# A change to a kernel

A Trainium2 kernel in raw Bass. Each change is traced through the code before it is run; then its result is given, and at the end why.

## The inputs

From the reference program:

~~~python
kernel_name = 'mk_adaln_d2_jaxref_r8_111f4b'
~~~

The reference program's inputs, by name, type and shape:

~~~text
L0_attn_x: float32 [8, 512, 128]
L0_attn_w_qkv: float32 [128, 384]
L0_attn_b_qkv: float32 [384]
L0_attn_w_proj: float32 [128, 128]
L0_attn_b_proj: float32 [128]
L0_ffn_W1: float32 [8, 256, 128]
L0_ffn_b1: float32 [8, 256]
L0_ffn_W2: float32 [8, 128, 256]
L0_ffn_b2: float32 [8, 128]
L0_ffn_Wg: float32 [8, 128]
L0_ffn_bg: float32 [8]
L0_c: float32 [8, 128]
L0_wmod: float32 [128, 768]
L1_attn_Wq: float32 [128, 768]
L1_attn_Wk: float32 [128, 768]
L1_attn_Wv: float32 [128, 1536]
L1_attn_Wg: float32 [128, 1536]
L1_attn_Wo: float32 [1536, 128]
L1_attn_conv_q: float32 [768, 4]
L1_attn_conv_k: float32 [768, 4]
L1_attn_conv_v: float32 [1536, 4]
L1_attn_Wgk: float32 [128, 12]
L1_attn_Wb: float32 [128, 12]
L1_attn_b_b: float32 [12]
L1_attn_A_log: float32 [12]
L1_attn_dt_bias: float32 [12]
L1_attn_g_norm_weight: float32 [128]
L1_ffn_router_w: float32 [128, 8]
L1_ffn_w1: float32 [128, 512]
L1_ffn_b1: float32 [512]
L1_ffn_w2: float32 [512, 128]
L1_ffn_b2: float32 [128]
L1_c: float32 [8, 128]
L1_wmod: float32 [128, 768]
~~~

## The kernel

This version passes the check below. Parts that the changes do not touch are left out, as marked.

~~~python
from contextlib import ExitStack
import concourse.bass as bass
from concourse import mybir
F32 = mybir.dt.float32
BF16 = mybir.dt.bfloat16
U32 = mybir.dt.uint32
ALU = mybir.AluOpType
ACT = mybir.ActivationFunctionType
AX = mybir.AxisListType
P = 128
MASKED = -1.0e30
ENTER, LEAVE = (0, 3), 4
# ... lines 13 to 19 stand in the diff
    "top_d": 1, "top_e": 1, "comb_ready": 1, "ct_ps": 1, "ct_sb": 1, "b2_ps": 1, "hid_ps": 16, "hid_sb": 16,
    "moe_ps": 8, "moe_acc": 8, "gb_ps": 1, "gb_z": 1, "gb_e": 1, "gk_ready": 1, "z_ps": 24, "tap0": 24, "taps": 24, "taps_added": 24,
# ... lines 22 to 28 stand in the diff
    "wo_done": 4, "rt_ps": 1, "rt_d": 1, "rt_e": 1, "rt_ready": 1, "f_ps": 4, "f_sb": 4, "f2_ps": 1,
}
def at(b, signal, k, ahead=0):
    return b * IN_ROW[signal.name] + ahead * IN_ROW[signal.name] + k
def wide(ap, shape):
    return ap.unsqueeze(len(ap.shape)).to_broadcast(shape)
def adaln_two_layers(nc, L0_attn_x, L0_attn_w_qkv, L0_attn_b_qkv, L0_attn_w_proj, L0_attn_b_proj, L0_ffn_W1, L0_ffn_b1,
                     L0_ffn_W2, L0_ffn_b2, L0_ffn_Wg, L0_ffn_bg, L0_c, L0_wmod, L1_attn_Wq, L1_attn_Wk, L1_attn_Wv,
                     L1_attn_Wg, L1_attn_Wo, L1_attn_conv_q, L1_attn_conv_k, L1_attn_conv_v, L1_attn_Wgk, L1_attn_Wb,
                     L1_attn_b_b, L1_attn_A_log, L1_attn_dt_bias, L1_attn_g_norm_weight, L1_ffn_router_w, L1_ffn_w1,
                     L1_ffn_b1, L1_ffn_w2, L1_ffn_b2, L1_c, L1_wmod, out):
    NB, T, D = L0_attn_x.shape
    NT = T // P
    HA, DA = 16, 8
    SA = DA ** -0.5
    PARTS = 3
# ... lines 45 to 47 left out
    HD, DK, DV = 12, 64, 128
    NP = HD // 2
    NG, GH = 3, 4
    NL, LH = 2, 6
    L_16, L_SB, L_PS = 3 * NL, 5 * NL, 8 * NL
    HS = [slice(0, 8, 2), slice(1, 8, 2), slice(8, 12)]
    BEFORE = [2, 2, 3]
# ... lines 55 to 61 left out
    with ExitStack() as ctx:
# ... lines 63 to 67 left out
        PS = [banks[:, 512 * i:512 * (i + 1)] for i in range(8)]
        def sig(name):
            return ctx.enter_context(nc.semaphore(name))
# ... lines 71 to 77 left out
        mask_q = sb("mask_q", [P, GH, P], BF16)
        mask_k = sb("mask_k", [P, GH, P], BF16)
# ... lines 80 to 140 left out
        pt = pt_a.rearrange("p (i h w) -> p i h w", i=2, h=HD)
# ... lines 142 to 145 left out
        rb, qse, dl, ob = heads(rb_a), heads(qse_a), heads(dl_a), heads(ob_a)
# ... lines 147 to 164 left out
        beta = sb("beta", [P, NT, HD])
        dec = sb("dec", [P, NT, 2, HD])
        neg_dec = sb("neg_dec", [P, NT, HD])
        dec_end = sb("dec_end", [P, NT, NP])
        ssq = sb("ssq", [P, NT, 2 * HD])
# ... lines 170 to 214 left out
        x_in, w_in, wc_in, gates_in = sig("x_in"), sig("w_in"), sig("wc_in"), sig("gates_in")
        v_pads = sig("v_pads")
        b2_gated, bp_gated, x_biased, lg_go = sig("b2_gated"), sig("bp_gated"), sig("x_biased"), sig("lg_go")
        xin_free, x_done, out_sent = sig("xin_free"), sig("x_done"), sig("out_sent")
        ln_var, ln_rstd, ln_xn, ln_ps, h_ready = [sig(n) for n in ("ln_var", "ln_rstd", "ln_xn", "ln_ps", "h_ready")]
        dve_step, act_step = sig("dve_step"), sig("act_step")
        qk_ps, qk_f, qk_parts, rest_made, v_ps, v_ready = [sig(n) for n in (
            "qk_ps", "qk_f", "qk_parts", "rest_made", "v_ps", "v_ready")]
        stacks_in = [sig("stacks_in_low"), sig("stacks_in_high")]
        parts_out = [sig("parts_out_q"), sig("parts_out_k")]
        s_ps, s_max, m_parts, m_ps, m_sb, m_out = [sig(n) for n in (
            "s_ps", "s_max", "m_parts", "m_ps", "m_sb", "m_out")]
        m_in = [sig("m_in_0"), sig("m_in_1")]
        st_ps, p_ready, pv_ps, y_sb, yt_ps, y_norm, y2_ps, y2_sb, proj_ps = [sig(n) for n in (
            "st_ps", "p_ready", "pv_ps", "y_sb", "yt_ps", "y_norm", "y2_ps", "y2_sb", "proj_ps")]
        lg_ps, top_d, top_e, comb_ready, ct_ps, ct_sb, b2_ps, hid_ps, hid_sb, moe_ps, moe_acc = [sig(n) for n in (
            "lg_ps", "top_d", "top_e", "comb_ready", "ct_ps", "ct_sb", "b2_ps", "hid_ps", "hid_sb", "moe_ps", "moe_acc")]
        gb_ps, gb_z, gb_e, gk_ready = [sig(n) for n in ("gb_ps", "gb_z", "gb_e", "gk_ready")]
        z_ps, tap0, taps, taps_added, qkv_t, vt_ps, v_tok = [sig(n) for n in (
            "z_ps", "tap0", "taps", "taps_added", "qkv_t", "vt_ps", "v_tok")]
        gm_ready, small_ps, kt_ps, qt_ps, dec_ready, k_sq, q_sq = [sig(n) for n in (
            "gm_ready", "small_ps", "kt_ps", "qt_ps", "dec_ready", "k_sq", "q_sq")]
        k_ss, q_ss, k_norm, q_norm, beta_ready, v_scaled, kd_ready = [sig(n) for n in (
            "k_ss", "q_ss", "k_norm", "q_norm", "beta_ready", "v_scaled", "kd_ready")]
# ... lines 239 to 244 stand in the diff
            "ks_ps", "r_ready", "qs_ps", "qse_ready", "yd_ps", "dl_ready", "pd_ps", "o_ready", "su_ps", "sd_ready", "s_ready")]
        gt_ps, gate_ready, osq_ready, ot_ready, of_ready, on_ready, og_ready, og_ps, ogt_ready, wo_ps, wo_done = [
            sig(n) for n in ("gt_ps", "gate_ready", "osq_ready", "ot_ready", "of_ready", "on_ready", "og_ready", "og_ps",
                             "ogt_ready", "wo_ps", "wo_done")]
        rt_ps, rt_d, rt_e, rt_ready, f_ps, f_sb, f2_ps = [sig(n) for n in (
            "rt_ps", "rt_d", "rt_e", "rt_ready", "f_ps", "f_sb", "f2_ps")]
        ln_bank = PS[0]
        qk_banks, v_bank = PS[0:2], PS[2]
        y2_bank, proj_bank = PS[4], PS[5]
        max_banks, y_bank, yt_bank = [PS[0], PS[7]], PS[5], PS[7]
        HALF = [(t, range(h, h + n)) for t, n in enumerate((8, 4, 2, 2)) for h in range(0, HG, n)]
        NU = len(HALF)
        UNITS = [(t, range(hs.start + HG * i, hs.stop + HG * i)) for i in range(2) for t, hs in HALF]
        def unit_banks(u):
            return [(1, 3), (3, 5)][u % 2] if u < NU else [(3, 5), (6, 8)][(u - NU) % 2]
        def unit_scores(u):
            t, hs = UNITS[u]
            a, z = unit_banks(u)
            per_bank = len(hs) // 2
# ... lines 264 to 289 left out
        low_banks, high_banks, ks_banks, su_banks = PS[0:3], PS[3:6], PS[5:8], PS[6:8]
# ... lines 291 to 301 left out
        for c in range(NT):
# ... lines 303 to 309 left out
            elif c:
# ... lines 311 to 391 left out
        def _(pe):
# ... lines 393 to 396 left out
            for i, (l, j) in enumerate([(l, j) for l in range(2) for j in (0, 1, 3, 4)]):
# ... lines 398 to 405 left out
            def transpose_norm(b, k):
                pe.wait_ge(ln_xn, at(b, ln_xn, k + 1))
                for t in range(NT):
                    last = tr(ln_bank[:, t * P:(t + 1) * P], xn[:, t, :], ident[:, :])
                last.then_inc(ln_ps, 1)
            def enter_norm(b, ahead):
                transpose_norm(b, ENTER[ahead])
            def enter_qkv(b, ahead):
                pe.wait_ge(h_ready, at(b, h_ready, ENTER[ahead] + 1))
# ... lines 415 to 421 left out
            def scores(b, ahead, u):
                t, hs = UNITS[u]
# ... lines 424 to 426 left out
                elif u == NU:
                    pe.wait_ge(stacks_in[1], at(b, stacks_in[1], 32, ahead))
                    pe.wait_ge(s_max, at(b, s_max, NU - 1, ahead))
                elif u != 1 and u != NU + 1:
                    pe.wait_ge(s_max, at(b, s_max, u - 1, ahead))
                e = (t + 1) * P
                per_bank = len(hs) // 2
                for i in range(2):
                    ps = PS[unit_banks(u)[0] + i][:, 0:per_bank * e].rearrange("p (h w) -> p h w", h=per_bank)
                    for j in range(per_bank):
                        h = hs[per_bank * i + j]
# ... lines 438 to 455 left out
            with pe.Fori(0, NB) as b:
                lowers = [0]
                def layer_norm(k):
# ... lines 459 to 462 left out
                    pe.wait_ge(h_ready, at(b, h_ready, k + 1))
# ... lines 464 to 469 left out
                def scores_t(h):
                    if h % HG == 0:
                        pe.wait_ge(m_in[h // HG], at(b, m_in[h // HG], 16))
                    for i, lot in enumerate(([0], [1], [2, 3])):
# ... lines 474 to 476 left out
                        elif h == HG:
                            pe.wait_ge(s_max, at(b, s_max, 2 * NU))
                        elif h:
# ... lines 480 to 599 left out
                def to_tokens(n):
# ... lines 601 to 605 left out
                    elif i >= 2:
# ... lines 607 to 610 left out
                def decays():
                    pe.wait_ge(gk_ready, at(b, gk_ready, 1))
                    steps_of = gk[:, :, :].rearrange("p c h -> p (c h)")
                    for k, mask in enumerate((upto, later, ones)):
# ... lines 615 to 617 left out
                def convolve(i):
                    tiles = lots(pe_stops)[i]
                    if i == 3:
                        pe.wait_ge(dt_ready, at(b, dt_ready, 2 * NG))
                    for n in range(tiles.start + (Z_LEAD if i else 0), min(tiles.stop + Z_LEAD, NCV)):
                        if n == Z_LEAD:
                            decays()
                        elif n == 2 * Z_LEAD:
# ... lines 626 to 639 left out
                def to_rows(c, first, done, banks):
                    for i, lot in enumerate((range(0, 4), range(4, NP))):
# ... lines 642 to 646 left out
                def keys(c):
                    if c == 0:
                        pe.wait_ge(qkv_t, at(b, qkv_t, NQK))
                    elif c == 1:
                        pe.wait_ge(pt_ready, at(b, pt_ready, NG))
# ... lines 652 to 655 left out
                    elif c > 2:
# ... lines 657 to 659 left out
                def queries(c):
                    if c == 1:
                        pe.wait_ge(pt_ready, at(b, pt_ready, NG))
                        keep_warm(5, 22)
                    to_rows(c, 0, qt_ps, q_banks(c))
                def mask(c):
                    pe.wait_ge(gm_ready, at(b, gm_ready, c + 1))
                    for g in range(NG):
                        if c == 0 and g == 0:
                            pe.wait_ge(dec_ready, at(b, dec_ready, 1))
                        elif c == 1 and g == 0:
                            pe.wait_ge(q_sq, at(b, q_sq, 2 * (c + 1)))
                        ps = l_banks(c)[g]
                        mm(ps[:, :], later[:, :], gm[:, GH * g:GH * (g + 1), :].rearrange("p h w -> p (h w)"), start=True, stop=False)
                        mm(ps[:, :], ident_bf[:, :], mask_k[:, :, :].rearrange("p h w -> p (h w)"), start=False, stop=True).then_inc(l_ps, 1)
                def key_row(g, j):
                    h = range(HD)[HS[g]][j]
                    return h, slice(DK * (h % 2), DK * (h % 2) + DK)
                def key_products(c, banks, with_first, done, ready):
                    sl = slice(c * P, (c + 1) * P)
                    for n, (g, j) in enumerate(BY_ROWS):
# ... lines 681 to 691 left out
                def gram(c):
                    if c == 0:
                        n = pe_stops[0] + Z_LEAD
                        pe.wait_ge(taps, at(b, taps, n - 2))
                        keep_warm(2 + n % 3, 20)
                    if c < 2:
                        pe.wait_ge(dt_ready, at(b, dt_ready, NG * (c + 1)))
                    else:
                        pe.wait_ge(o_ready, at(b, o_ready, NG * (c - 1)))
                    if c > 2:
                        pe.wait_ge(wo_done, at(b, wo_done, c - 2))
                    key_products(c, g_banks(c), NP, g_ps, lambda g: None)
                def attend(c):
                    def multiplied(g):
                        if c < 2:
                            pe.wait_ge(gd_ready, at(b, gd_ready, NG * c + g + 1))
                    key_products(c, qk2_banks(c), 0, qk2_ps, multiplied)
# ... lines 709 to 715 stand in the diff
                        pe.wait_ge(gd_ready, at(b, gd_ready, NG * (c + 2)))
                        pe.wait_ge(pt_ready, at(b, pt_ready, NG * (c + 2)))
                    else:
                        pe.wait_ge(o_ready, at(b, o_ready, NG * c))
                        pe.wait_ge(wo_done, at(b, wo_done, c - 1))
                    for s in range(8):
                        keep_warm(3, {3: 4, 4: 2, 6: 2}.get(s, 0))
                        for g in range(NL):
                            if s == 1:
                                pe.wait_ge(lv_16, at(b, lv_16, n16 + g + 1))
                            elif s == 3:
                                pe.wait_ge(lv_16, at(b, lv_16, n16 + 2 * NL + g + 1))
                            elif s == 4:
                                pe.wait_ge(lv_sb, at(b, lv_sb, nsb + g + 1))
                            elif s == 6:
                                pe.wait_ge(lv_sb, at(b, lv_sb, nsb + NL + g + 1))
                            elif s == 7:
# ... lines 733 to 736 left out
                            for j in range(LH):
# ... lines 738 to 745 left out
                                for q in (0, DK) if s != 4 else (0,):
                                    r = slice(q, q + DK)
                                    up, low = slice(q, q + 32), slice(q + 32, q + DK)
                                    if s == 0:
                                        out_at, lhs, rhs = ps[r, o:o + DK], bms[c % 2][r, h, r], t16[r, h, :]
                                    elif s == 1:
                                        out_at, lhs, rhs = ps[r, o:o + DK], ub[r, h, :], x16[r, h, :]
                                    elif s == 2:
                                        out_at, lhs, rhs = ps[r, o:o + DK], x16[r, h, :], ub[r, h, :]
                                    elif s == 3:
                                        out_at, lhs, rhs = ps[low, o:o + 32], bms[c % 2][up, h, low], tw[up, h, 0:32]
                                    elif s == 4:
# ... lines 758 to 761 left out
                            last.then_inc(lv_ps, 1)
                def gate_proj(c):
                    for g in range(NG):
                        if c + 2 < NT and g == 2:
                            pe.wait_ge(gd_ready, at(b, gd_ready, NG * (c + 3)))
                        elif c + 2 == NT and g == 2:
                            pe.wait_ge(o_ready, at(b, o_ready, NG * (c + 1)))
                        elif c + 1 == NT and g == 0:
                            pe.wait_ge(wo_done, at(b, wo_done, c - 1))
                        elif c + 1 == NT and g == 1:
# ... lines 772 to 774 left out
                def scan(c):
                    sl = slice(c * P, (c + 1) * P)
                    pe.wait_ge(s_ready, at(b, s_ready, 2 * c + 1))
                    if c + 1 == NT:
                        pe.wait_ge(h_ready, at(b, h_ready, ENTER[1] + 1))
# ... lines 780 to 784 left out
                    for name, done, banks in (("ks", ks_ps, ks_banks), ("qs", qs_ps, low_banks)):
                        if name == "qs" and c + 2 < NT:
                            pe.wait_ge(q_sq, at(b, q_sq, 2 * (c + 3)))
                            pe.wait_ge(dt_ready, at(b, dt_ready, NG * (c + 3)))
                        elif name == "qs" and c + 1 == NT:
                            pe.wait_ge(qk_f, at(b, qk_f, 2, 1))
                            pe.wait_ge(v_ready, at(b, v_ready, 1, 1))
                        for n, (g, j) in enumerate(BY_ROWS):
# ... lines 793 to 801 left out
                    for g in range(NG):
                        if g == 0 and c + 2 < NT:
                            pe.wait_ge(lv_sb, at(b, lv_sb, L_SB * (c + 1)))
                        if g == 0 and c == 0:
                            pe.wait_ge(x_zero, at(b, x_zero, 1))
                        pe.wait_ge(r_ready, at(b, r_ready, NG * c + g + 1))
                        ps = high_banks[g]
                        for j, h in enumerate(range(HD)[HS[g]]):
                            last = mm(ps[:, j * P:(j + 1) * P], xw[:, h, :], rb[:, h, :], start=True, stop=True)
                        last.then_inc(yd_ps, 1)
                    if c + 1 < NT:
                        pe.wait_ge(kd_ready, at(b, kd_ready, c + 1))
                        for i, lot in enumerate((range(0, 4), range(4, NP))):
                            pe.wait_ge(dl_ready, at(b, dl_ready, NG * c + (2 if i == 0 else 3)))
                            ps = su_banks[i]
                            for n in lot:
                                for s in range(2):
                                    last = mm(ps[DK * s:DK * (s + 1), n % 4 * DV:(n % 4 + 1) * DV], kd[:, c % 2, 2 * n + s, :],
                                              dl[:, 2 * n + s, :], start=True, stop=True)
                            last.then_inc(su_ps, 1)
                    for g in range(NG):
                        if c + 1 == NT:
                            pe.wait_ge(dl_ready, at(b, dl_ready, NG * c + g + 1))
                        pe.wait_ge(qse_ready, at(b, qse_ready, NG * c + g + 1))
                        ps = low_banks[g]
                        for j, h in enumerate(range(HD)[HS[g]]):
                            last = mm(ps[:, j * P:(j + 1) * P], pt[:, c % 2, h, :], dl[:, h, :], start=True, stop=True)
                        last.then_inc(pd_ps, 1)
                def project(c):
# ... lines 831 to 834 left out
                    for g in range(NG):
# ... lines 836 to 840 left out
                        for j in range(GH):
                            last = tr(ps[:, j * P:(j + 1) * P], og[:, GH * g + j, :], ident[:, :])
# ... lines 843 to 881 left out
        def _(dve):
            V = nc.vector
            pro = [0]
            def then(ins):
                pro[0] += 1
                ins.then_inc(dve_pro, 1)
# ... lines 888 to 917 left out
            def step():
                steps[0] += 1
                return at(row[0], dve_step, steps[0])
            def statistics(b, k, src):
# ... lines 922 to 932 left out
                V.tensor_tensor(mv[:, 1, :], mv[:, 1, :], mv[:, 2, :], ALU.add).then_inc(ln_var, 1)
            def normalise(b, k, src):
                dve.wait_ge(ln_rstd, at(b, ln_rstd, k + 1))
                for t in range(NT):
                    last = V.tensor_scalar(xn[:, t, :], src[:, t, :], mv[:, 0, t:t + 1], rstd[:, t:t + 1], ALU.subtract, ALU.mult)
                last.then_inc(ln_xn, 1)
            def modulate(b, k, dst, mod):
                dve.wait_ge(ln_ps, at(b, ln_ps, k + 1))
                V.tensor_scalar(dst, ln_bank[:, :], mod[:, 1:2], mod[:, 0:1], ALU.mult, ALU.add).then_inc(h_ready, 1)
# ... lines 942 to 954 left out
            def row_max(b, ahead, u):
                t, hs = UNITS[u]
                dve.wait_ge(s_ps, at(b, s_ps, u + 1, ahead))
                dst = mx[:, hs.start:hs.stop, t].rearrange("p (i h) -> p i h", i=2)
# ... lines 959 to 979 left out
            with dve.Fori(0, NB) as b:
# ... lines 981 to 994 left out
                for g in range(4):
# ... lines 996 to 999 left out
                    V.tensor_tensor(y_tok[:, :, 32 * g:32 * (g + 1)].rearrange("p c (h d) -> p c h d", d=DA), ps[:, :, :, 0:DA],
                                    wide(rec[:, :, :], [P, NT, 4, DA]), ALU.mult).then_inc(y_norm, 1)
# ... lines 1002 to 1079 left out
                V.reciprocal(beta[:, :, :], zb).then_inc(gk_ready, 1)
                def convolve(i):
                    for n in lots(tap_stops)[i]:
                        dve.wait_ge(tap0, at(b, tap0, n + 1))
                        ps, a = z_bank(n), acc[:, n % 4, :]
                        for k in (2, 3):
                            ins = V.scalar_tensor_tensor(a[:, k:T], ps[:, 0:T - k], conv[:, n, 3 - k:4 - k], a[:, k:T], ALU.mult, ALU.add)
                            if k < 3:
                                ins.then_inc(dve_step, 1)
                                dve.wait_ge(dve_step, step())
                        ins.then_inc(taps, 1)
                def keys(c):
                    dve.wait_ge(k_sq, at(b, k_sq, 2 * c + 2))
                    V.reduce_sum(ssq[:, c, HD:2 * HD], ksq.rearrange("p (h d) -> p h d", d=DK), AX.X).then_inc(k_ss, 1)
                def queries(c):
                    dve.wait_ge(q_sq, at(b, q_sq, 2 * c + 2))
                    V.reduce_sum(ssq[:, c, 0:HD], qsq.rearrange("p (h d) -> p h d", d=DK), AX.X).then_inc(q_ss, 1)
                def key_scale(c):
                    if c == 0:
# ... lines 1099 to 1110 stand in the diff
                        V.tensor_tensor(bms[c % 2][:, hs, :], g_banks(c)[g][:, :].rearrange("p (h t) -> p h t", h=GH), dt[:, hs, :], ALU.mult).then_inc(gd_ready, 1)
                def attend(c):
                    for g, hs in enumerate(HS):
                        dve.wait_ge(qk2_ps, at(b, qk2_ps, NG * c + g + 1))
                        V.tensor_tensor(pt[:, c % 2, hs, :], qk2_banks(c)[g][:, :].rearrange("p (h t) -> p h t", h=GH), dt[:, hs, :], ALU.mult).then_inc(pt_ready, 1)
                def subst(c):
                    dve.wait_ge(b_in, at(b, b_in, 16 * (c + 1)))
                    if c:
                        dve.wait_ge(t_out, at(b, t_out, 32 * c))
                    V.tensor_copy(blk_t[:, :], eye16[:, :]).then_inc(dve_step, 1)
                    dve.wait_ge(dve_step, step())
                    cols = blk_t[:, :].rearrange("p (k c) -> p c k", c=BS)
                    a = blk[:, :].rearrange("p (k i) -> p i k", i=BS)
                    for i in range(1, BS):
                        tmp = blk_tmp[0:NBK * HD, 0:i * i].rearrange("p (c k) -> p c k", k=i)
                        V.tensor_tensor(tmp, cols[:, 0:i, 0:i], a[:, i, 0:i].unsqueeze(1).to_broadcast([NBK * HD, i, i]), ALU.mult).then_inc(dve_step, 1)
# ... lines 1127 to 1129 left out
                    V.tensor_copy(blk_x[:, :].rearrange("p (c k) -> p c k", k=BS), cols).then_inc(t_ready, 1)
                def levels(c):
                    dve.wait_ge(t_in, at(b, t_in, 16 * 16 * (c + 1)))
                    for s in range(3):
                        for g in range(NL):
                            hs = slice(LH * g, LH * (g + 1))
                            dve.wait_ge(lv_ps, at(b, lv_ps, L_PS * c + NL * s + g + 1))
                            ps = level_bank(s, g)[:, 0:LH * DK].rearrange("p (h t) -> p h t", h=LH)
                            if s == 0:
                                if c == 0 and g == 0:
                                    dve.wait_ge(z_ps, at(b, z_ps, NCV))
                                ins = V.tensor_tensor(ub[:, hs, :], ps, mask16d[:, :].unsqueeze(1).to_broadcast([P, LH, DK]), ALU.mult)
                            elif s == 1:
# ... lines 1143 to 1146 left out
                                V.tensor_tensor(xw[0:DK, hs, 0:DK], x16[0:DK, hs, :], ps[0:DK], ALU.subtract)
                                ins = V.tensor_tensor(xw[DK:P, hs, DK:P], x16[DK:P, hs, :], ps[DK:P], ALU.subtract)
                            else:
                                ins = V.tensor_tensor(tw[:, hs, :], t16[:, hs, :], ps, ALU.subtract)
                            ins.then_inc(lv_16, 1)
                def scan(c):
                    dve.wait_ge(v_scaled, at(b, v_scaled, c + 1))
                    for g in range(NG):
                        dve.wait_ge(ks_ps, at(b, ks_ps, NG * c + g + 1))
                        ps = ks_banks[g]
                        for j, h in enumerate(range(HD)[HS[g]]):
                            ins = V.scalar_tensor_tensor(rb[:, h, :], ps[:, j * P:(j + 1) * P], neg_dec[:, c, h:h + 1], v_all[:, c, h, :], ALU.mult, ALU.add)
                        ins.then_inc(r_ready, 1)
                    if c + 1 < NT:
                        dve.wait_ge(sd_ready, at(b, sd_ready, c + 1))
                        for i in range(2):
# ... lines 1163 to 1165 left out
                            ns = slice(4 * i, min(4 * i + 4, NP))
                            n = ns.stop - ns.start
                            V.tensor_tensor(state[:, ns, :], su_banks[i][:, 0:n * DV].rearrange("p (n v) -> p n v", n=n), sdec[:, ns, :], ALU.add).then_inc(s_ready, 1)
                    for g, hs in enumerate(HS):
# ... lines 1170 to 1173 left out
                        V.tensor_tensor(ob[:, hs, :], low_banks[g][:, :].rearrange("p (h t) -> p h t", h=GH), qse[:, hs, :], ALU.add).then_inc(o_ready, 1)
# ... lines 1175 to 1186 left out
                def square(c):
                    for g, hs in enumerate(HS):
                        dve.wait_ge(osq_ready, at(b, osq_ready, c + g + 1))
                        last = V.reduce_sum(fac[:, 0, hs], osq[:, hs, :], AX.X)
# ... lines 1191 to 1193 left out
                def scale(c):
# ... lines 1195 to 1197 left out
                    if c + 1 < NT:
                        V.tensor_tensor(ob, ob, wide(fac[:, 1, :], [P, HD, DV]), ALU.mult).then_inc(on_ready, 1)
                    else:
                        for g in range(NG):
                            dve.wait_ge(og_ready, at(b, og_ready, c + g + 1))
                            hs = slice(GH * g, GH * (g + 1))
                            V.tensor_tensor(og[:, hs, :], og[:, hs, :], wide(fac[:, 1, hs], [P, GH, DV]), ALU.mult).then_inc(on_ready, 1)
# ... lines 1205 to 1234 left out
                V.tensor_tensor(ex, logits, wide(tot, [P, NT, NE]), ALU.subtract).then_inc(rt_d, 1)
# ... lines 1236 to 1243 left out
                V.tensor_tensor(p2, top[:, :, 0:2], wide(r1, [P, NT, 2]), ALU.mult).then_inc(dve_step, 1)
# ... lines 1245 to 1249 left out
                V.tensor_tensor(p2, p2, wide(r1, [P, NT, 2]), ALU.mult).then_inc(dve_step, 1)
# ... lines 1251 to 1270 left out
        def _(act):
            A = nc.scalar
# ... lines 1273 to 1284 left out
            def step():
                steps[0] += 1
                return at(row[0], act_step, steps[0])
            def deviation(b, k):
                act.wait_ge(ln_var, at(b, ln_var, k + 1))
                A.activation(lnv[:, :], mv[:, 1, :], ACT.Ln, scale=1.0 / D, bias=eps5[:, 0:1]).then_inc(act_step, 1)
                act.wait_ge(act_step, step())
                A.activation(rstd[:, :], lnv[:, :], ACT.Exp, scale=-0.5).then_inc(ln_rstd, 1)
# ... lines 1293 to 1306 left out
            with act.Fori(0, NB) as b:
# ... lines 1308 to 1311 left out
                def copy_maxima(i):
                    act.wait_ge(m_ps, at(b, m_ps, i + 1))
                    A.copy(m_t[:, i, :], max_banks[i][0:MR, 0:P // 2].bitcast(BF16)).then_inc(m_sb, 1)
                def copy_y(g):
                    act.wait_ge(pv_ps, at(b, pv_ps, g + 1))
                    A.copy(y32[:, g, :], y_bank[:, :]).then_inc(y_sb, 1)
                copy_maxima(0)
                for h in range(HA):
# ... lines 1320 to 1322 left out
                    for i, n in enumerate((T, T - P, T - 2 * P + P)):
# ... lines 1324 to 1332 left out
                A.copy(y_t, y2_bank[:, :]).then_inc(y2_sb, 1)
# ... lines 1334 to 1336 left out
                for n in range(NE * HT):
                    if n == 2 * HT:
                        act.wait_ge(ct_ps, at(b, ct_ps, 1))
                        A.copy(comb_t[:, :], comb_bank[0:NE, :]).then_inc(ct_sb, 1)
# ... lines 1341 to 1348 left out
                A.activation(az, az, ACT.Exp).then_inc(act_step, 1)
                act.wait_ge(act_step, step())
# ... lines 1351 to 1363 left out
                def copy_v(i):
                    act.wait_ge(vt_ps, at(b, vt_ps, i + 1))
                    A.copy(v_all[:, :, i, :], vt_bank(i)[:, :].rearrange("p (c v) -> p c v", c=NT)).then_inc(v_tok, 1)
                def decays():
                    act.wait_ge(small_ps, at(b, small_ps, 1))
                    sums = dec_bank[:, 0:3 * NT * HD].rearrange("p (k c h) -> p k c h", k=3, c=NT)
                    for k in range(2):
                        A.activation(dec[:, :, k, :], sums[:, k, :, :], ACT.Exp)
# ... lines 1372 to 1389 left out
                def keys(c):
                    if c:
                        act.wait_ge(kd_ready, at(b, kd_ready, c))
                    for i, n in enumerate((512, 256)):
                        act.wait_ge(kt_ps, at(b, kt_ps, 2 * c + i + 1))
                        ps = k_banks(c)[i]
                        A.copy(ktok[:, 512 * i:512 * i + n], ps[:, 0:n])
                        A.activation(ksq[:, 512 * i:512 * i + n], ps[:, 0:n], ACT.Square).then_inc(k_sq, 1)
                def queries(c):
                    for i, n in enumerate((512, 256)):
                        act.wait_ge(qt_ps, at(b, qt_ps, 2 * c + i + 1))
                        A.activation(qsq[:, 512 * i:512 * i + n], q_banks(c)[i][:, 0:n], ACT.Square).then_inc(q_sq, 1)
                def key_scale(c):
                    act.wait_ge(k_ss, at(b, k_ss, c + 1))
                    A.activation(ssq[:, c, HD:2 * HD], ssq[:, c, HD:2 * HD], ACT.Ln, bias=eps6[:, 0:1]).then_inc(act_step, 1)
                    act.wait_ge(act_step, step())
                    A.activation(rn[:, c, HD:2 * HD], ssq[:, c, HD:2 * HD], ACT.Exp, scale=0.5).then_inc(act_step, 1)
                    act.wait_ge(act_step, step())
                    A.activation(ssq[:, c, HD:2 * HD], ssq[:, c, HD:2 * HD], ACT.Exp, scale=-1.0).then_inc(k_norm, 1)
                def query_scale(c):
                    act.wait_ge(q_ss, at(b, q_ss, c + 1))
                    A.activation(ssq[:, c, 0:HD], ssq[:, c, 0:HD], ACT.Ln, bias=eps6[:, 0:1]).then_inc(act_step, 1)
                    act.wait_ge(act_step, step())
                    A.activation(rn[:, c, 0:HD], ssq[:, c, 0:HD], ACT.Exp, scale=-0.5).then_inc(q_norm, 1)
                def mask(c):
                    for g in range(NG):
                        act.wait_ge(l_ps, at(b, l_ps, NG * c + g + 1))
                        if c and g == 0:
                            act.wait_ge(pt_ready, at(b, pt_ready, NG * c))
                        A.activation(dt[:, GH * g:GH * (g + 1), :].rearrange("p h t -> p (h t)"), l_banks(c)[g][:, :], ACT.Exp).then_inc(dt_ready, 1)
                def levels(c):
                    lower = [(slice(32, 64), slice(0, 32)), (slice(96, P), slice(64, 96))]
                    for s in range(3, 8):
                        for g in range(NL):
                            hs = slice(LH * g, LH * (g + 1))
                            act.wait_ge(lv_ps, at(b, lv_ps, L_PS * c + NL * s + g + 1))
                            ps = level_bank(s, g)[:, 0:LH * DK].rearrange("p (h t) -> p h t", h=LH)
                            if s == 3:
                                for r, q in lower:
                                    ins = A.copy(u32[r, hs, :], ps[r, :, 0:32])
                            elif s == 4:
                                r, q = lower[0]
                                ins = A.mul(tw[r, hs, q], ps[r, :, q], -1.0)
                            elif s == 5:
                                for r, q in lower:
                                    ins = A.mul(xw[q, hs, r], ps[q, :, 32:DK], -1.0)
                            elif s == 6:
                                ins = A.copy(u64[DK:P, hs, :], ps[DK:P])
                            else:
                                ins = A.mul(xw[0:DK, hs, DK:P], ps[0:DK], -1.0)
                            ins.then_inc(lv_sb, 1)
                def gate_silu(c):
                    nc.scalar.preload_act_table_set("silu_and_others")
                    for g in range(NG):
                        act.wait_ge(gt_ps, at(b, gt_ps, NG * c + g + 1))
                        A.activation(gate(c)[:, GH * g:GH * (g + 1), :].rearrange("p h v -> p (h v)"), gate_banks(c)[g][:, :], ACT.Silu).then_inc(gate_ready, 1)
                    nc.scalar.preload_act_table_set(EXP_LN)
                def scan(c):
                    for g in range(NG):
                        act.wait_ge(qs_ps, at(b, qs_ps, NG * c + g + 1))
                        ps = low_banks[g]
                        for j, h in enumerate(range(HD)[HS[g]]):
                            ins = A.mul(qse[:, h, :], ps[:, j * P:(j + 1) * P], dec[:, c, 0, h:h + 1])
# ... lines 1453 to 1462 stand in the diff
                        A.activation(osq[:, hs, :], ob[:, hs, :], ACT.Square).then_inc(osq_ready, 1)
                def rms(c):
                    act.wait_ge(ot_ready, at(b, ot_ready, c + 1))
                    A.activation(fac[:, 0, :], fac[:, 0, :], ACT.Ln, scale=1.0 / DV, bias=eps5[:, 0:1]).then_inc(act_step, 1)
                    act.wait_ge(act_step, step())
                    A.activation(fac[:, 2, :], fac[:, 0, :], ACT.Exp, scale=-0.5).then_inc(of_ready, 1)
                def project(c):
                    act.wait_ge(o_ready, at(b, o_ready, NG * (c + 1)))
                    for g in range(NG):
                        act.wait_ge(og_ps, at(b, og_ps, NG * c + g + 1))
                        A.copy(ogt[:, GH * g:GH * (g + 1), :], og_banks[g][:, :].rearrange("p (h t) -> p h t", h=GH)).then_inc(ogt_ready, 1)
                walk = {"conv": convolve, "values": values, "keys": keys, "queries": queries, "key_scale": key_scale, "query_scale": query_scale,
                        "mask": mask, "levels": levels, "gate": gate_silu, "scan": scan, "square": square, "rms": rms, "project": project,
                        "enter_stats": lambda ahead: enter_stats(b, ahead), "enter_qkv": lambda ahead: enter_qkv(b, ahead)}
                for name, c in act_stages:
                    if name in walk:
# ... lines 1479 to 1489 left out
        def _(pool):
            G = nc.gpsimd
            pro = [0]
            def then(ins):
                pro[0] += 1
                ins.then_inc(pool_pro, 1)
                pool.wait_ge(pool_pro, pro[0])
            def keep(ap, pattern, base, step, fill, op=ALU.is_ge):
                return G.affine_select(out=ap, in_=ap, compare_op=op, fill=fill, base=base, pattern=pattern, channel_multiplier=step)
            m16 = mask16[:, :].rearrange("p (q k i) -> p q k i", q=4, k=2)
            G.memset(ident[:, :], 0.0)
            G.memset(ident_bf[:, :], 0.0)
            G.memset(ones[:, :], 1.0)
            G.memset(v_pad[:, 1:32 - DA], 0.0)
            G.memset(v_pad[:, 0:1], 1.0)
            G.memset(later[:, :], 1.0)
            G.memset(upto[:, :], 1.0)
            G.memset(mask_q[:, :, :], 0.0)
            G.memset(mask_k[:, :, :], 0.0)
            G.memset(m16[:, :, 0, :], 1.0)
            G.memset(m16[:, :, 1, :], 0.0)
            G.memset(eye16[:, :], 0.0)
            G.memset(eps5[:, :], 1e-5)
            then(G.memset(eps6[:, :], 1e-6))
            G.memset(eye16[:, 0:BS * BS:BS + 1], 1.0)
# ... lines 1515 to 1518 left out
            keep(mask_q[:, :, :], [[0, GH], [-1, P]], 0, 1, MASKED)
            keep(mask_k[:, :, :], [[0, GH], [1, P]], 0, -1, MASKED)
            then(keep(mask16[:, :].rearrange("p (q i) -> p q i", q=4), [[-32, 4], [0, 32]], -16, 1, 0.0))
            G.iota(iota8[:, :], pattern=[[1, NE]], base=0, channel_multiplier=0, allow_small_or_imprecise_dtypes=True)
            then(keep(mask16[:, :].rearrange("p (q i) -> p q i", q=4), [[32, 4], [0, 32]], 31, -1, 0.0))
            G.tensor_copy(mask16d[0:DK, :], mask16[0:DK, 0:DK])
            G.tensor_copy(mask16d[DK:P, :], mask16[DK:P, DK:P]).then_inc(masks_made, 1)
            def parts(b, ahead, i):
# ... lines 1527 to 1530 left out
                G.tensor_tensor(qkp[:, i, 0, :], f, one, ALU.mult).then_inc(qk_parts, 1)
                pool.wait_ge(qk_parts, at(b, qk_parts, PARTS * i + 1, ahead))
                G.tensor_tensor(rest[:, :], f, qkp[:, i, 0, :], ALU.subtract).then_inc(rest_made, 1)
                pool.wait_ge(rest_made, at(b, rest_made, 2 * i + 1, ahead))
                G.tensor_tensor(qkp[:, i, 1, :], rest[:, :], one, ALU.mult).then_inc(qk_parts, 1)
                pool.wait_ge(qk_parts, at(b, qk_parts, PARTS * i + 2, ahead))
                G.tensor_tensor(rest[:, :], rest[:, :], qkp[:, i, 1, :], ALU.subtract).then_inc(rest_made, 1)
                pool.wait_ge(rest_made, at(b, rest_made, 2 * i + 2, ahead))
                G.tensor_tensor(qkp[:, i, 2, :], rest[:, :], one, ALU.mult).then_inc(qk_parts, 1)
# ... lines 1540 to 1544 left out
            def enter_qkv(b, ahead):
# ... lines 1546 to 1550 left out
                G.tensor_tensor(v32[:, :, :, DA:32], pad, pad, ALU.mult).then_inc(v_pads, 1)
            enter_q(0, 0)
            enter_k(0, 0)
            enter_qkv(0, 0)
            pool.wait_ge(consts_in, CONSTS)
            with pool.Fori(0, NB) as b:
                pool.wait_ge(gates_in, at(b, gates_in, 16))
                G.tensor_tensor(gated[:, 1, :], b2f[:, :], gates[:, 3, :], ALU.mult).then_inc(b2_gated, 1)
                G.tensor_tensor(gated[:, 0, :], bproj[:, :], gates[:, 0, :], ALU.mult).then_inc(bp_gated, 1)
                pool.wait_ge(bp_gated, at(b, bp_gated, 1))
                pool.wait_ge(ln_xn, at(b, ln_xn, 1))
                G.tensor_tensor(xin[:, :, :], xin[:, :, :], gated[:, 0, :].unsqueeze(1).to_broadcast([P, NT, D]), ALU.add).then_inc(x_biased, 1)
                def convolve(i):
                    for n in lots(add_stops)[i]:
                        pool.wait_ge(taps, at(b, taps, n + 1))
                        G.tensor_tensor(acc[:, n % 4, 1:T], acc[:, n % 4, 1:T], acc2[:, n % 3, 0:T - 1], ALU.add).then_inc(taps_added, 1)
                def mask(c):
                    if c == 0:
                        pool.wait_ge(gk_ready, at(b, gk_ready, 1))
# ... lines 1570 to 1577 stand in the diff
                        G.tensor_tensor(bms[c % 2][:, hs, :], bms[c % 2][:, hs, :], wide(beta[:, c, hs], [P, GH, P]), ALU.mult).then_inc(bm_ready, 1)
                    pool.wait_ge(dec_ready, at(b, dec_ready, 1))
                    pool.wait_ge(k_sq, at(b, k_sq, 2 * (c + 1)))
                    if c >= 2:
                        pool.wait_ge(su_ps, at(b, su_ps, 2 * (c - 1)))
                    G.tensor_tensor(kd[:, c % 2, :, :], ktok.rearrange("p (h d) -> p h d", d=DK), wide(dec[:, c, 1, :], [P, HD, DK]), ALU.mult).then_inc(kd_ready, 1)
                def scan(c):
# ... lines 1585 to 1600 stand in the diff
                    pool.wait_ge(yd_ps, at(b, yd_ps, NG * (c + 1)))
                    pool.wait_ge(o_ready, at(b, o_ready, NG * (c + 1)))
                    G.tensor_tensor(osq, ob, ob, ALU.mult).then_inc(osq_ready, 1)
                def scale(c):
                    if c + 1 < NT:
                        pool.wait_ge(on_ready, at(b, on_ready, c + 1))
                        pool.wait_ge(gate_ready, at(b, gate_ready, NG * (c + 1)))
                        G.tensor_tensor(og, ob, gate(c)[:, :, :], ALU.mult).then_inc(og_ready, 1)
                    else:
                        for g in range(NG):
                            hs = slice(GH * g, GH * (g + 1))
                            pool.wait_ge(gate_ready, at(b, gate_ready, NG * c + g + 1))
                            if g == 0:
                                pool.wait_ge(o_ready, at(b, o_ready, NG * NT))
                            pool.wait_ge(og_ps, at(b, og_ps, NG * c))
                            G.tensor_tensor(og[:, hs, :], ob[:, hs, :], gate(c)[:, hs, :], ALU.mult).then_inc(og_ready, 1)
# ... lines 1617 to 1623 left out
        def _(sp):
# ... lines 1625 to 1627 left out
            def enter_parts(b, ahead):
                of_q = stack_rows[0][0:KS].rearrange("(n r d) h t -> n r h d t", n=PARTS, r=PARTS)
                of_k = stack_rows[1][0:KS].rearrange("(r n d) h t -> n r h d t", n=PARTS, r=PARTS)
                for i, rows in enumerate((of_q, of_k)):
# ... lines 1632 to 1638 left out
                for i in range(2):
                    for stack, source, out in zip((q_stack, k_stack), stack_rows, parts_out):
                        if i == 0:
                            sp.wait_ge(out, at(b, out, IN_ROW[out.name], ahead))
                        hs = slice(8 * i, 8 * i + 8)
                        sp.dma_start(stack[:, hs, :], source[:, hs, :]).then_inc(stacks_in[i], 16)
# ... lines 1645 to 1658 left out
            sp.wait_ge(spare_rows, 32)
            sp.wait_ge(out_sent, 16)
            enter_parts(0, 0)
            sp.wait_ge(rows_out, 16)
            with sp.Fori(0, NB) as b:
                maxima(b, 0)
                sp.wait_ge(x_done, at(b, x_done, 1))
                sp.dma_start(gates[:, :, :].rearrange("p i d -> p (i d)"),
                                gate_rows[bass.ds(b, 1), :].rearrange("a n -> (a n)").partition_broadcast(P)).then_inc(gates_in, 16)
                sp.wait_ge(weights_out, 32)
                sp.dma_start(w1t.rearrange("p n m -> p (n m)"), w1_bounce).then_inc(w_in, 16)
                sp.dma_start(w2t.rearrange("p n m -> p (n m)"), w2_bounce).then_inc(w_in, 16)
                nq, nv = HD * DK, HD * DV
                sp.dma_start(wconv[:, 0:nq], L1_attn_Wq).then_inc(wc_in, 16)
                sp.dma_start(wconv[:, nq:2 * nq], L1_attn_Wk).then_inc(wc_in, 16)
                sp.dma_start(wconv[:, 2 * nq:2 * nq + nv], L1_attn_Wv).then_inc(wc_in, 16)
# ... lines 1675 to 1681 stand in the diff
                    sp.wait_ge(b_out, at(b, b_out, 16 * NBK * (c + 1)))
                    sp.dma_start(blk[:, :], b_bounce.rearrange("q h j i -> (q h) (j i)")).then_inc(b_in, 16)
                    sp.wait_ge(t_ready, at(b, t_ready, c + 1))
                    sp.dma_start(t_bounce[0].rearrange("q h i k -> (q h) (i k)"), blk_t[:, :]).then_inc(t_out, 16)
                    sp.dma_start(t_bounce[1].rearrange("q h i k -> (q h) (i k)"), blk_x[:, :]).then_inc(t_out, 16)
                    sp.wait_ge(t_out, at(b, t_out, 32 * (c + 1)))
                    for q in range(NBK):
                        r, d = slice(BS * q, BS * (q + 1)), slice(BS * q % DK, BS * q % DK + BS)
                        sp.dma_start(t16[r, :, d], t_bounce[0, q].rearrange("h i k -> i h k")).then_inc(t_in, 16)
                        sp.dma_start(x16[r, :, d], t_bounce[1, q].rearrange("h i k -> i h k")).then_inc(t_in, 16)
                enter_parts(b, 1)
            for i in range(2):
                sp.wait_ge(stacks_in[i], at(NB, stacks_in[i], 32))
_INS = ['L0_attn_x', 'L0_attn_w_qkv', 'L0_attn_b_qkv', 'L0_attn_w_proj', 'L0_attn_b_proj', 'L0_ffn_W1', 'L0_ffn_b1', 'L0_ffn_W2',
        'L0_ffn_b2', 'L0_ffn_Wg', 'L0_ffn_bg', 'L0_c', 'L0_wmod', 'L1_attn_Wq', 'L1_attn_Wk', 'L1_attn_Wv', 'L1_attn_Wg',
        'L1_attn_Wo', 'L1_attn_conv_q', 'L1_attn_conv_k', 'L1_attn_conv_v', 'L1_attn_Wgk', 'L1_attn_Wb', 'L1_attn_b_b',
# ... lines 1698 to 1716 left out
~~~

## The check

Each version is built for the chip and then run in the instruction-level simulator with its race detector on. The run must end, and the outputs must be finite and agree with the reference within bounds. A version can fail by a data race, a semaphore race, a deadlock, NaN or inf, wrong values, a read of memory that it has not written, or a refusal by the build. The simulator fills memory that was never written with NaN and refuses most reads of bytes that still belong to an earlier tile.

## Change 1, to the kernel above

~~~diff
--- before.py
+++ after.py
@@ -13,7 +13,7 @@
 EXP_LN = "natural_log_exp_and_others"
 IN_ROW = {
     "x_in": 16, "b2_gated": 1, "bp_gated": 1, "x_biased": 1, "w_in": 32, "wc_in": 48, "gates_in": 16, "v_pads": 1, "xin_free": 1, "x_done": 1, "out_sent": 16,
-    "ln_var": 4, "ln_rstd": 4, "ln_xn": 4, "ln_ps": 4, "h_ready": 4, "dve_step": 215, "act_step": 21, "pool_step": 0,
+    "ln_var": 4, "ln_rstd": 4, "ln_xn": 4, "ln_ps": 4, "h_ready": 4, "dve_step": 219, "act_step": 21, "pool_step": 0,
     "qk_ps": 2, "qk_f": 2, "qk_parts": 6, "rest_made": 4, "v_ps": 1, "v_ready": 1, "parts_out_q": 144, "parts_out_k": 144, "stacks_in_low": 32, "stacks_in_high": 32, "s_ps": 22,
     "s_max": 22, "m_parts": 2, "m_ps": 2, "m_sb": 2, "m_out": 32, "m_in_0": 16, "m_in_1": 16, "st_ps": 48,
     "p_ready": 48, "pv_ps": 4, "y_sb": 4, "yt_ps": 4, "y_norm": 4, "y2_ps": 1, "y2_sb": 1, "proj_ps": 1, "lg_ps": 1,
@@ -22,7 +22,7 @@
     "qkv_t": 24, "vt_ps": 12, "v_tok": 12, "gm_ready": 4, "small_ps": 1, "kt_ps": 8, "qt_ps": 8, "dec_ready": 1,
     "k_sq": 8, "q_sq": 8, "k_ss": 4, "q_ss": 4, "k_norm": 4, "q_norm": 4, "beta_ready": 4, "v_scaled": 4, "kd_ready": 4, "lower_ps": 16, "l_ps": 12,
     "dt_ready": 12, "g_ps": 12, "gd_ready": 12, "qk2_ps": 12, "pt_ready": 12,
-    "bm_ready": 12, "b_out": 512, "b_in": 64, "t_ready": 4, "t_out": 128, "t_in": 1024, "x_zero": 1, "lv_ps": 64, "lv_16": 24,
+    "bm_ready": 6, "dt_scaled": 6, "pt_scaled": 2, "b_out": 512, "b_in": 64, "t_ready": 4, "t_out": 128, "t_in": 1024, "x_zero": 1, "lv_ps": 64, "lv_16": 24,
     "lv_sb": 40, "ks_ps": 12, "r_ready": 12, "qs_ps": 12, "qse_ready": 12, "yd_ps": 12, "dl_ready": 12, "pd_ps": 12,
     "o_ready": 12, "su_ps": 6, "sd_ready": 3, "s_ready": 7, "gt_ps": 12, "gate_ready": 12, "osq_ready": 6,
     "ot_ready": 4, "of_ready": 4, "on_ready": 6, "og_ready": 6, "og_ps": 12, "ogt_ready": 12, "wo_ps": 4,
@@ -239,6 +239,7 @@
         lower_ps = sig("lower_ps")
         l_ps, dt_ready, g_ps, gd_ready, qk2_ps, pt_ready, bm_ready = [sig(n) for n in (
             "l_ps", "dt_ready", "g_ps", "gd_ready", "qk2_ps", "pt_ready", "bm_ready")]
+        dt_scaled, pt_scaled = sig("dt_scaled"), sig("pt_scaled")
         b_out, b_in, t_ready, t_out, t_in = [sig(n) for n in ("b_out", "b_in", "t_ready", "t_out", "t_in")]
         x_zero, lv_ps, lv_16, lv_sb, lv_go = [sig(n) for n in ("x_zero", "lv_ps", "lv_16", "lv_sb", "lv_go")]
         ks_ps, r_ready, qs_ps, qse_ready, yd_ps, dl_ready, pd_ps, o_ready, su_ps, sd_ready, s_ready = [sig(n) for n in (
@@ -709,7 +710,8 @@
                 def levels(c):
                     n16, nsb = L_16 * c, L_SB * c
                     pe.wait_ge(t_in, at(b, t_in, 16 * 16 * (c + 1)))
-                    pe.wait_ge(bm_ready, at(b, bm_ready, NG * (c + 1)))
+                    if c >= 2:
+                        pe.wait_ge(gd_ready, at(b, gd_ready, NG * (c + 1)))
                     if c == 0:
                         pe.wait_ge(taps, at(b, taps, NCV))
                     if c + 1 < NT:
@@ -1099,12 +1101,16 @@
                         dve.wait_ge(dec_ready, at(b, dec_ready, 1))
                         V.tensor_scalar(neg_dec[:, :, :], dec[:, :, 0, :], -1.0, None, ALU.mult)
                     dve.wait_ge(k_norm, at(b, k_norm, c + 1))
-                    V.tensor_tensor(beta[:, c, :], beta[:, c, :], ssq[:, c, HD:2 * HD], ALU.mult).then_inc(beta_ready, 1)
+                    V.tensor_tensor(beta[:, c, :], beta[:, c, :], ssq[:, c, HD:2 * HD], ALU.mult).then_inc(dve_step, 1)
+                    dve.wait_ge(dve_step, step())
+                    V.tensor_tensor(dec[:, c, 1, :], dec[:, c, 1, :], beta[:, c, :], ALU.mult).then_inc(beta_ready, 1)
                 def gram(c):
                     for g, hs in enumerate(HS):
                         dve.wait_ge(g_ps, at(b, g_ps, NG * c + g + 1))
-                        if g != 1:
+                        if c < 2 and g != 1:
                             dve.wait_ge(dt_ready, at(b, dt_ready, NG * c + BEFORE[g]))
+                        elif g != 1:
+                            dve.wait_ge(dt_scaled, at(b, dt_scaled, NG * (c - 2) + BEFORE[g]))
                         if c >= 2 and g == 0:
                             dve.wait_ge(lv_ps, at(b, lv_ps, L_PS * (c - 2) + 7 * NL))
                             dve.wait_ge(b_out, at(b, b_out, 16 * NBK * (c - 1)))
@@ -1453,10 +1459,7 @@
                         ins.then_inc(qse_ready, 1)
                     for g in range(NG):
                         act.wait_ge(yd_ps, at(b, yd_ps, NG * c + g + 1))
-                        ps = high_banks[g]
-                        for j, h in enumerate(range(HD)[HS[g]]):
-                            ins = A.mul(dl[:, h, :], ps[:, j * P:(j + 1) * P], beta[:, c, h:h + 1])
-                        ins.then_inc(dl_ready, 1)
+                        A.copy(dl[:, HS[g], :], high_banks[g][:, :].rearrange("p (h v) -> p h v", h=GH)).then_inc(dl_ready, 1)
                 def square(c):
                     for g, hs in enumerate(HS):
                         act.wait_ge(o_ready, at(b, o_ready, NG * c + g + 1))
@@ -1570,8 +1573,14 @@
                     else:
                         pool.wait_ge(l_ps, at(b, l_ps, NG * c))
                     G.tensor_tensor(gm[:, :, :], upto[:, :].unsqueeze(1).to_broadcast([P, HD, P]), wide(gk[:, c, :], [P, HD, P]), ALU.mult).then_inc(gm_ready, 1)
+                def scale_decays(c):
+                    pool.wait_ge(beta_ready, at(b, beta_ready, c + 1))
+                    for g in range(NG):
+                        hs = slice(GH * g, GH * (g + 1))
+                        pool.wait_ge(dt_ready, at(b, dt_ready, NG * c + g + 1))
+                        G.tensor_tensor(dt[:, hs, :], dt[:, hs, :], wide(beta[:, c, hs], [P, GH, P]), ALU.mult).then_inc(dt_scaled, 1)
                 def gram(c):
-                    for g, hs in enumerate(HS):
+                    for g, hs in enumerate(HS if c < 2 else ()):
                         pool.wait_ge(gd_ready, at(b, gd_ready, NG * c + g + 1))
                         if g == 0:
                             pool.wait_ge(beta_ready, at(b, beta_ready, c + 1))
@@ -1585,16 +1594,22 @@
                     if c + 1 < NT:
                         pool.wait_ge(s_ready, at(b, s_ready, 2 * c + 1))
                         G.tensor_tensor(sdec, state[:, :, :], wide(dec_end[:, c, :], [P, NP, DV]), ALU.mult).then_inc(sd_ready, 1)
+                    if c + 2 < NT:
+                        scale_decays(c + 2)
                 def levels(c):
                     if c == 0:
                         pool.wait_ge(qkv_t, at(b, qkv_t, NCV))
                         pool.wait_ge(gm_ready, at(b, gm_ready, 3))
                         zero = v_pad[DK:P, 1:2].unsqueeze(1).to_broadcast([P - DK, HD, DK])
                         G.tensor_tensor(xw[DK:P, :, 0:DK], zero, zero, ALU.mult).then_inc(x_zero, 1)
+                        pool.wait_ge(x_zero, at(b, x_zero, 1))
+                        for i in range(2):
+                            pool.wait_ge(pt_ready, at(b, pt_ready, NG * (i + 1)))
+                            G.tensor_tensor(pt[:, i, :, :], pt[:, i, :, :], wide(beta[:, i, :], [P, HD, P]), ALU.mult).then_inc(pt_scaled, 1)
                 def scale_v(c):
                     pool.wait_ge(v_tok, at(b, v_tok, HD))
                     if c == 0:
-                        pool.wait_ge(x_zero, at(b, x_zero, 1))
+                        pool.wait_ge(pt_scaled, at(b, pt_scaled, 2))
                     pool.wait_ge(k_norm, at(b, k_norm, c + 1))
                     G.tensor_tensor(v_all[:, c, :, :], v_all[:, c, :, :], wide(rn[:, c, HD:2 * HD], [P, HD, DV]), ALU.mult).then_inc(v_scaled, 1)
                 def rms(c):
@@ -1675,7 +1690,10 @@
                 maxima(b, 1)
                 tokens(b, 1)
                 for c in range(NT):
-                    sp.wait_ge(bm_ready, at(b, bm_ready, NG * (c + 1)))
+                    if c < 2:
+                        sp.wait_ge(bm_ready, at(b, bm_ready, NG * (c + 1)))
+                    else:
+                        sp.wait_ge(gd_ready, at(b, gd_ready, NG * (c + 1)))
                     for q in range(NBK):
                         r = slice(BS * q, BS * (q + 1))
                         sp.dma_start(b_bounce[q].rearrange("h j i -> j h i"), bms[c % 2][r, :, r]).then_inc(b_out, 16)
~~~

### Trace

1. The hunks, in order.
- `IN_ROW`: `dve_step` 215→219; `bm_ready` 12→6; new `dt_scaled` 6, `pt_scaled` 2.
- Two new semaphores.
- PE `levels`: the `bm_ready` wait goes; c≥2 waits `gd_ready` NG·(c+1).
- DVE `key_scale`: adds `dec[:, c, 1, :] *= beta[:, c, :]` after a `dve_step` wait; `beta_ready` moves onto it.
- DVE `gram`: c≥2 waits `dt_scaled` instead of `dt_ready`.
- ACT `scan`: `dl` becomes a plain copy of `high_banks[g]`.
- Pool: new `scale_decays` (`dt *= beta`), called at the end of `scan(c)` for c+2; `gram` scales `bms` only for c<2; `levels(0)` scales `pt[:, 0:2]`; `scale_v(0)` waits `pt_scaled`.
- SP: c≥2 waits `gd_ready` before reading `bms`.

2. Counts. `gm_ready` 4 and `t_ready` 4 give NT = 4, NG = 3. `key_scale` runs four times (`beta_ready` 4), one new step each: 215+4 = 219. `bm_ready`: c = 0, 1, three each, 6; SP waits 3 and 6. `dt_scaled`: `scan(0)` and `scan(1)`, 6; DVE waits `NG*(c-2)+BEFORE[g]` give 2, 3 and 5, 6. `pt_scaled`: 2. All agree with the table.

3. Arithmetic. Before, `dl` = beta·yd with beta per partition (token), and `dl` fed two products that contract over that token: `mm(..., kd[...], dl[...])` and `mm(..., pt[...], dl[...])`. After, beta must sit in both `kd` and `pt`. `kd` = `ktok`·`dec[:, c, 1, :]`, which now holds beta. `pt` for c<2 is scaled in `levels(0)` with slot i = chunk i; for c≥2, `pt` and `bms` both come from `dt`, scaled once by `scale_decays`, and Pool `gram` skips `bms`. Each gets beta exactly once. `neg_dec` and `qse` use `dec[:, :, 0, :]`, untouched. The lines writing `dec_end` are left out.

4. `dec[:, c, 1, :]`. Does `kd` read it before DVE scales it? For c<2 Pool `gram` holds `pool.wait_ge(beta_ready, ... c + 1)` at g = 0. For c≥2 that loop is empty and the wait goes with it; `scale_decays(c)` carries the same wait, and it precedes `gram(c)` if the Pool walk has `scan(c-2)` before `gram(c)`. The stage lists are left out. The DVE write follows `dec_ready` (waited at c = 0), and its read of `beta` follows the `dve_step` wait.

5. `dt` in `scale_decays(2)`. Writer: ACT `mask(2)`, met by `dt_ready` 7, 8, 9 for heads 0-3, 4-7, 8-11. DVE `gram(2)` reads `HS[0]` = 0, 2, 4, 6 after `dt_scaled` 2, `HS[1]` under the same wait, `HS[2]` after 3. `attend(2)` reads `dt` with only a `qk2_ps` wait, so it leans on following `gram(2)` in the DVE queue. Overwrite by ACT `mask(3)`: `pt_ready` 9, which follows `attend(2)`, hence `dt_scaled` 3. Ordered.

6. Deadlock through the new waits? `scale_decays(c+2)` needs `dt_ready` NG·(c+3) and `key_scale(c+2)`. PE `scan(c)` already waits `dt_ready ... NG * (c + 3)` and `q_sq ... 2 * (c + 3)`, so `mask(c+2)` and `queries(c+2)` come before `scan(c)`. DVE `gram(c+2)` needs `g_ps`, which PE gives after `o_ready` NG·(c+1), so after DVE `scan(c)`. Whether `key_scale(c+2)` needs anything Pool issues after `scan(c)`: it needs `kd_ready` c+2 from Pool `gram(c+1)`, and the position of that is left out. Pool `levels(0)` waits `pt_ready` 6, as PE `levels(0)` does already (`pt_ready ... NG * (c + 2)`). No cycle appears in the printed lines.

7. `bms` for PE `levels`. For c≥2 DVE `gram` is the last writer, and `gd_ready` covers PE and SP. For c<2 Pool is the last writer; PE waits `t_in` 256·(c+1), and SP issues those DMAs after `sp.wait_ge(bm_ready, ...)` and the `b_out`, `t_ready`, `t_out` waits. The chain orders it.

8. `pt` for chunks 0 and 1. Pool reads after `pt_ready` 3 and 6. `beta[:, i, :]` must already be scaled: Pool `gram(i)` waited `beta_ready`, and `gram(1)` before `levels(0)` is not printed but matches PE `levels(0)` waiting `gd_ready` 6. PE reads `pt[:, 0]` in `scan(0)` after `r_ready`; DVE `scan(0)` starts with `v_scaled` 1; Pool `scale_v(0)` waits `pt_scaled` 2 before incrementing `v_scaled`. Both slots are covered. DVE `attend(2)` rewrites slot 0 after PE's products, which follow `o_ready` 3.

9. The `dl` copy. `high_banks[g]` columns j·128 hold head `range(HD)[HS[g]][j]`, and `dl[:, HS[g], :]` is [128, 4, 128] in that order. PSUM read on ACT is legal; the same `yd_ps` wait guards the bank. One increment per g keeps 12.

10. What the removed `A.mul` ordered. ACT's reads of `beta` vanish; Pool now reads `beta` in `scale_decays` and `levels(0)`. The next row's `V.reciprocal(beta...)` on DVE follows `gram(3)` (`dt_scaled` 6) and `scan(0)` (`v_scaled`), so those reads are complete.

11. Pool neighbours. The Trainium skill, page GPSIMD Engine Reference, states that consecutive Pool instructions are no barrier between cores. The new instructions touch each partition's own `dt`, `pt`, `beta`, none written by the Pool instruction before. `x_zero` is now waited inside `levels(0)`, before `scale_v(0)`, so that order is kept. New Pool operands are all SBUF, strided broadcasts like the existing `bms` line.

12. Semaphore ambiguity. `dt_scaled` and `pt_scaled` each have one producer engine, with instructions issued back to back without a wait between them; waits on partial values (`dt_scaled` 2, 5) are like the existing use of single-engine counts, and the Trainium skill describes that queue as strict FIFO per core with completion requiring all eight cores, so increments arrive in order. `beta_ready` remains with one producer.

13. Waits lost with Pool `gram` at c≥2: `gd_ready` NG·c+g+1. The `kd` write keeps `dec_ready`, `k_sq` and `su_ps` 2·(c−1), which guards the slot read by PE `scan(c-2)`. ACT `keys(c+1)` still waits `kd_ready`. `kd_ready` may come earlier, which relaxes nothing printed.

14. Weighing. Counts match, beta enters `kd`, `pt` and `bms` once each, and every printed new access has an ordering wait. The riskiest new access is the `kd` read of the scaled `dec[:, c, 1, :]` for c≥2, closed by `pool.wait_ge(beta_ready, at(b, beta_ready, c + 1))` in `scale_decays`, given `scan(c-2)` before `gram(c)` on Pool; next is PE's read of scaled `pt`, closed by `pool.wait_ge(pt_scaled, ... 2)`. A deadlock or race from the unprinted stage order is the remaining possibility. The version is expected to pass.

Verdict before the run: it passes the check (chance of passing: 66 in 100).

### Result

The version passed the check. It also gave the right result on a Trainium2 chip.

## Why change 1 passed

A near version failed with a data race:

~~~text
RaceCondition: Serialization hazard (Pool instruction with Q7 core 0 reading SBUF partitions 64-79 then Pool instruction with Q7 core 4 reading SBUF partitions 64-79): the earlier instruction is Pool instruction #81 and engine Pool is only synchronized with Pool instructions through #80 when the current instruction issues; two Q7 cores both reading, or both writing, the same 16 SBUF partitions at the same time can corrupt data and hang the Pool engine (seen on trn2 hardware). Make the Pool engine wait for the earlier instruction's completion before it issues the current one.
Earlier instruction:
[cut]
~~~

From that version to this one:

~~~diff
--- before.py
+++ after.py
@@ -1603,4 +1603,5 @@
                         zero = v_pad[DK:P, 1:2].unsqueeze(1).to_broadcast([P - DK, HD, DK])
                         G.tensor_tensor(xw[DK:P, :, 0:DK], zero, zero, ALU.mult).then_inc(x_zero, 1)
+                        pool.wait_ge(x_zero, at(b, x_zero, 1))
                         for i in range(2):
                             pool.wait_ge(pt_ready, at(b, pt_ready, NG * (i + 1)))
@@ -1609,5 +1610,4 @@
                     pool.wait_ge(v_tok, at(b, v_tok, HD))
                     if c == 0:
-                        pool.wait_ge(x_zero, at(b, x_zero, 1))
                         pool.wait_ge(pt_scaled, at(b, pt_scaled, 2))
                     pool.wait_ge(k_norm, at(b, k_norm, c + 1))
~~~

The weakest place was Pool `levels(0)`. The `x_zero` instruction, `G.tensor_tensor(xw[DK:P, :, 0:DK], zero, zero, ALU.mult)`, reads `v_pad[DK:P, 1:2]`, partitions 64-127. The change puts the scaling of `pt[:, i, :, :]`, over all 128 partitions, directly behind it.

The deciding rule comes from the message: two Q7 cores must not both read the same 16 partitions at once. There core 0 and then core 4 read 64-79. This fits an instruction starting at partition 64 followed by a full-width one, so #81 is likely the `x_zero` instruction and the current one likely the `pt[:, 0]` scaling. The near version had only the `pt_ready` wait between them, which DVE increments; Pool was synchronized through #80 only. This version puts `pool.wait_ge(x_zero, at(b, x_zero, 1))` between the two. In the original kernel that wait stood in `scale_v(0)`, likely the next Pool work after `levels(0)`.

The near version on a chip: not run.

The trace in hindsight. The forecast was right, but the trace missed the risk that broke the near version. Step 11 saw the moved `x_zero` wait, tested only writes before reads, and credited the wait only with ordering `scale_v(0)`, which holds; what it newly guards is the `pt` scaling. Step 14 therefore ranked `kd` and PE's `pt` read first. Steps 2, 3, 7 and 8 carried the outcome, and their counts recompute.

Step 12 is false in "without a wait between them": a `dt_ready` or `pt_ready` wait precedes each instruction; none waits on the `dt_scaled` or `pt_scaled` instruction before it.

Steps 4, 5, 6 and 8 rested on unprinted stage order, step 3 on unprinted `dec_end` lines. The pass settles them: no deadlock, no reported race, right values, also on the chip.

To carry over. When a full-width Pool instruction is inserted behind one whose operands start at partition 64, as `xw[DK:P, ...]` does, check that Pool waits for the earlier instruction's completion before the new one issues, even if the two share no tensor.
